# Conditioned adapter, layer normalisation and top-two multi-head expert mixture

A Trainium2 kernel in raw Bass, and a series of changes to it. Each change is traced through the code, then its result is given.

The first phase runs 16 samples through four-slot rings: the tensor engine transposes and multiplies, the scalar and vector engines evacuate PSUM, and the Pool engine adds the up-projection bias and computes the inverse deviation. It leaves high and low float32r parts of the heads in DRAM and router differences and exponentials in SBUF, and `choose_two` picks two experts per head in 14 chained steps. The second phase runs 16 pairs of units through all experts, weights them by the route, sums them, and from pair `LAG` on projects one finished sample per pair. One PSUM bank, `B_AUX`, is shared in turn by the route transposes, the head mixing and the output projection. Counting semaphores order the engines; several start at `START` so that a wait for the initial state is met.

## The inputs

The reference program's inputs, by name, type and shape:

~~~text
x: float32 [16, 256, 256]
itok_B_0_6: int32 [16]
L0_cond_down_w: float32 [8, 256, 128]
L0_cond_down_b: float32 [8, 128]
L0_cond_up_w: float32 [8, 128, 256]
L0_cond_up_b: float32 [8, 256]
L0_cond_ln_g: float32 [8, 256]
L0_cond_ln_b: float32 [8, 256]
L0_ffn_Wm: float32 [256, 256]
L0_ffn_bm: float32 [256]
L0_ffn_expert_emb: float32 [32, 16]
L0_ffn_W1: float32 [16, 32, 128]
L0_ffn_b1: float32 [16, 128]
L0_ffn_W2: float32 [16, 128, 32]
L0_ffn_b2: float32 [16, 32]
L0_ffn_Wo: float32 [256, 256]
L0_ffn_bo: float32 [256]
~~~

## The kernel

This version passes the check below.

~~~python
from contextlib import ExitStack
import concourse.bass as bass
from concourse import mybir
F32 = mybir.dt.float32
F32R = mybir.dt.float32r
I32 = mybir.dt.int32
ALU = mybir.AluOpType
ACT = mybir.ActivationFunctionType
AX_X = mybir.AxisListType.X
P = 128
SAMPLES, TOK, D = 16, 256, 256
T2 = TOK // P
CC = D // P
PROFILES, NECK = 8, 128
HEADS, HD = 8, 32
EXPERTS, HID = 16, 128
EPS = 1e-5
CHUNK = 1024
SPC = CHUNK // TOK
CHUNKS = SAMPLES // SPC
UNITS = CHUNKS * HEADS
HALF = 512
GROUPS, GE = 4, 4
HPT = P // HD
HE = HEADS * EXPERTS
RING = 4
LEAD = 6
LAG = SPC
TAIL = 3
START = 1
PROJECT_AT = (0, 3), (1, 2), (2, 1), (2, 3)
CHOOSE = 14
DOWN, UP, DB, LG, LB, UB = 0, 256, 512, 513, 515, 517
PW = UB + D
def at_least(eng, sem, value):
    if not isinstance(value, int) or value > 0:
        eng.wait_ge(sem, value)
def from_start(eng, sem, value):
    if not isinstance(value, int) or value > 0:
        eng.wait_ge(sem, value + START)
def carried(eng, ticks):
    eng.sem_inc(ticks, 1)
def build(nc, x, ids, prof, wm, bm, emb, w1, b1, w2, b2, wo, bo, ident, sel, rank, out):
    with ExitStack() as ctx:
        def sb(name, shape, dt=F32):
            return ctx.enter_context(nc.sbuf_tensor(name, shape, dt))
        def sem(name):
            return ctx.enter_context(nc.semaphore(name))
        parts_d = nc.dram_tensor("parts_scratch", (CHUNKS, HEADS, 2, HD, CHUNK), F32, kind="Internal").ap()
        route_d = nc.dram_tensor("route_scratch", (CHUNKS, HE, CHUNK), F32, kind="Internal").ap()
        mixed_d = nc.dram_tensor("mixed_scratch", (CHUNKS, HEADS * HD, CHUNK), F32, kind="Internal").ap()
        psum = ctx.enter_context(nc.psum_tensor("psum", [P, 8, HALF], F32))
        ids_s = sb("ids_s", [1, SAMPLES], I32)
        wm_s = sb("wm_s", [P, CC, D])
        bm_s = sb("bm_s", [P, CC])
        emb_s = sb("emb_s", [P, HPT * EXPERTS])
        w1_s = sb("w1_s", [P, EXPERTS, HID], F32R)
        b1_s = sb("b1_s", [P, EXPERTS])
        w2_s = sb("w2_s", [P, EXPERTS, HD])
        b2_s = sb("b2_s", [P, GROUPS])
        wo_s = sb("wo_s", [P, CC, D])
        bo_s = sb("bo_s", [P, D])
        ident_s = sb("ident_s", [P, P])
        sel_s = sb("sel_s", [P, HD])
        rank_s = sb("rank_s", [P, TOK])
        minus_half = sb("minus_half", [P, T2])
        eps_s = sb("eps_s", [P, T2])
        xin = [sb(f"xin{i}", [P, T2, D]) for i in range(RING)]
        pf = [sb(f"pf{i}", [P, PW]) for i in range(RING)]
        xb = [sb(f"xb{i}", [P, T2, D]) for i in range(2)]
        zT = sb("zT", [P, TOK])
        y = [sb(f"y{i}", [P, T2, D]) for i in range(2)]
        stats = sb("stats", [P, T2, 6])
        mv = [sb(f"mv{i}", [P, T2, 2]) for i in range(2)]
        vareps = sb("vareps", [P, T2])
        rstd = [sb(f"rstd{i}", [P, T2]) for i in range(2)]
        yn = sb("yn", [P, T2, D])
        mix_last = sb("mix_last", [P, CC, CHUNK])
        hT = [mix_last[:, i, 0:HALF].rearrange("p (c t) -> p c t", c=CC) for i in range(2)]
        xT, ynT = (mix_last[:, i, HALF:CHUNK].rearrange("p (c t) -> p c t", c=CC) for i in range(2))
        hi = [sb(f"hi{i}", [P, CC, TOK], F32R) for i in range(2)]
        lo = [sb(f"lo{i}", [P, CC, TOK], F32R) for i in range(2)]
        lmax = sb("lmax", [P, T2 * HEADS])
        ldiff = sb("ldiff", [P, SAMPLES, T2 * HE])
        prob = sb("prob", [P, SAMPLES, T2 * HE])
        t_q = sb("t_q", [P, T2 * HE])
        t_s = sb("t_s", [P, T2 * HE])
        t_one = sb("t_one", [P, T2 * HE])
        t_rest = sb("t_rest", [P, T2 * HE])
        t_two = sb("t_two", [P, T2 * HE])
        t_m = sb("t_m", [P, T2 * HEADS])
        t_z = sb("t_z", [P, T2 * HEADS])
        t_rz = sb("t_rz", [P, T2 * HEADS])
        route = sb("route", [P, T2 * HE])
        routeT = sb("routeT", [P, TOK])
        parts = [sb(f"parts{i}", [P, CHUNK], F32R) for i in range(2)]
        wb = [sb(f"wb{i}", [P, GROUPS, CHUNK]) for i in range(2)]
        hid = [sb(f"hid{i}", [P, GE, CHUNK]) for i in range(2)]
        w1_raw = hid[0][:, 0:2].rearrange("p a (e i) -> p (a e) i", i=HID)
        wout = sb("wout", [P, GROUPS, CHUNK])
        total = [sb(f"total{i}", [P, CHUNK]) for i in range(2)]
        mixed = [sb(f"mixed{i}", [P, TOK]) for i in range(2)]
        mixT = sb("mixT", [P, CC, TOK])
        xres = sb("xres", [P, T2, D])
        fin = sb("fin", [P, T2, D])
        xres_last, fin_last = xin, xb + y
        ids_loaded, head_consts, tail_consts = sem("ids_loaded"), sem("head_consts"), sem("tail_consts")
        x_loaded = [sem(f"x_loaded{i}") for i in range(RING)]
        pf_loaded = [sem(f"pf_loaded{i}") for i in range(RING)]
        parts_stored = [sem(f"parts_stored{i}") for i in range(2)]
        route_stored, mixed_stored, out_stored = sem("route_stored"), sem("mixed_stored"), sem("out_stored")
        parts_loaded, wb_loaded = sem("parts_loaded"), sem("wb_loaded")
        mixT_loaded, xres_loaded = sem("mixT_loaded"), sem("xres_loaded")
        xres_last_loaded = sem("xres_last_loaded")
        early_loaded = sem("early_loaded")
        last_loaded = [sem(f"last_loaded{i}") for i in range(SPC)]
        half_set = sem("half_set")
        sp_ticks, dve_ticks = sem("sp_ticks"), sem("dve_ticks")
        w1_high, w1_split = sem("w1_high"), sem("w1_split")
        xb_ready = sem("xb_ready")
        xT_done, xT_ready = sem("xT_done"), sem("xT_ready")
        z_done, z_ready = sem("z_done"), sem("z_ready")
        y_done, y_ready = sem("y_done"), sem("y_ready")
        stats_ready, mv_ready = sem("stats_ready"), sem("mv_ready")
        rstd_step = sem("rstd_step")
        yn_ready = sem("yn_ready")
        ynT_done, ynT_ready = sem("ynT_done"), sem("ynT_ready")
        hT_done, hT_ready = sem("hT_done"), sem("hT_ready")
        hi_ready, lo_ready = sem("hi_ready"), sem("lo_ready")
        logits_done, lmax_ready, ldiff_ready = sem("logits_done"), sem("lmax_ready"), sem("ldiff_ready")
        prob_ready = sem("prob_ready")
        choose_step = sem("choose_step")
        routeT_done, routeT_ready = sem("routeT_done"), sem("routeT_ready")
        hidden_done = sem("hidden_done")
        gelu_done = sem("gelu_done")
        expert_done = sem("expert_done")
        weighted = sem("weighted")
        summed = sem("summed")
        mixed_done, mixed_ready = sem("mixed_done"), sem("mixed_ready")
        proj_done, xres_biased, fin_ready = sem("proj_done"), sem("xres_biased"), sem("fin_ready")
        B_LOGIT, B_XT, B_YNT, B_Z, B_HT, B_Y = range(6)
        B_OUT, B_AUX = 6, 7
        def back(b, k, lag):
            return b + (k - lag) // RING, (k - lag) % RING
        def steps(step, eng, between=None):
            for k in range(RING):
                step(0, k)
            if between:
                between()
            with eng.Fori(1, SAMPLES // RING) as b:
                for k in range(RING):
                    step(b, k)
            for k in range(TAIL):
                step(SAMPLES // RING, k)
        def within(b, k):
            return not isinstance(b, int) or 0 <= RING * b + k < SAMPLES
        def choosing(b):
            return not isinstance(b, int)
        def pairs(eng, pair):
            pair(0, True, False, False)
            with eng.Fori(1, LAG) as p:
                pair(p, True, True, False)
            with eng.Fori(LAG, SAMPLES - LEAD) as p:
                pair(p, True, True, True)
            pair(SAMPLES - LEAD, False, True, True)
            with eng.Fori(SAMPLES - LEAD + 1, SAMPLES) as p:
                pair(p, False, False, True)
        def hidden_banks(k, n):
            i = (k + n) % 3
            return psum[:, 2 * i:2 * i + 2].rearrange("p b t -> p (b t)")
        block = ctx.enter_context(nc.Block())
        @block.sync
        def _(sp):
            for begun in (route_stored, mixed_stored, out_stored, *parts_stored):
                sp.sem_inc(begun, START)
            sp.dma_start(ids_s[:], ids.rearrange("(a n) -> a n", a=1)).then_inc(ids_loaded, 16)
            def load_sample(b, k):
                s = RING * b + k
                at_least(sp, xb_ready, 2 * (s - RING + 1))
                at_least(sp, xT_done, s - RING + 1)
                carried(sp, sp_ticks)
                sp.dma_start(xin[k][:], x[bass.ds(s, 1)].rearrange("a (t p) d -> p (a t) d", p=P)).then_inc(x_loaded[k], 16)
                at_least(sp, ynT_ready, 2 * (s - RING + 1))
                at_least(sp, y_done, s - RING + 1)
                carried(sp, sp_ticks)
                pid = sp.value_load(ids_s[0:1, bass.ds(s, 1)], min_val=0, max_val=PROFILES - 1)
                sp.dma_start(pf[k][:], prof[bass.ds(pid, 1)].rearrange("a p n -> (a p) n")).then_inc(pf_loaded[k], 16)
            def store_parts(b, k):
                s = RING * b + k
                for l, (ready, n, buf) in enumerate(((hi_ready, 2 * s + 2, hi), (lo_ready, s + 1, lo))):
                    sp.wait_ge(ready, n)
                    carried(sp, sp_ticks)
                    for c in range(CC):
                        dst = parts_d[bass.ds(b, 1), HPT * c:HPT * (c + 1), l, :, k * TOK:(k + 1) * TOK]
                        sp.dma_start(dst.rearrange("a h d t -> (a h) d t"),
                                     buf[k % 2][:, c, :].bitcast(F32)).then_inc(parts_stored[k % 2], 16)
            sp.wait_ge(ids_loaded, 16)
            load_sample(0, 0)
            for dst, src in ((ident_s, ident), (wm_s, wm), (bm_s, bm), (emb_s, emb)):
                sp.dma_start(dst[:], src).then_inc(head_consts, 16)
            load_sample(0, 1)
            for q in range(P // HD):
                sp.dma_start(w1_raw[HD * q:HD * (q + 1)], w1.rearrange("e d i -> d e i")).then_inc(tail_consts, 16)
            for dst, src in ((b1_s, b1), (w2_s, w2), (b2_s, b2), (wo_s, wo), (bo_s, bo), (sel_s, sel), (rank_s, rank)):
                sp.dma_start(dst[:], src).then_inc(tail_consts, 16)
            def step(b, k):
                ahead = (b, k + 2) if k < 2 else (b + 1, k - 2)
                if within(*ahead):
                    load_sample(*ahead)
                if within(*back(b, k, 3)):
                    store_parts(*back(b, k, 3))
                if choosing(b) and k >= 2:
                    store_route(2 * b + k - 4)
            def store_route(s):
                from_start(sp, routeT_ready, s + 1)
                carried(sp, sp_ticks)
                from_start(sp, route_stored, 16 * s)
                carried(sp, sp_ticks)
                dst = route_d[bass.ds(s // SPC, 1), :, bass.ds((s % SPC) * TOK, TOK)]
                sp.dma_start(dst.rearrange("a r t -> (a r) t"), routeT[:]).then_inc(route_stored, 16)
            def load_parts(u, k):
                at_least(sp, hidden_done, EXPERTS * (u - 1))
                at_least(sp, parts_loaded, 16 * u)
                carried(sp, sp_ticks)
                src = parts_d.rearrange("c h l d t -> (c h) (l d) t")[bass.ds(u, 1)]
                sp.dma_start(parts[k][:].bitcast(F32), src.to_broadcast([2, 2 * HD, CHUNK])).then_inc(parts_loaded, 16)
            def load_wb(u, k, stored):
                at_least(sp, weighted, 2 * GROUPS * (u - 1))
                at_least(sp, wb_loaded, 16 * u)
                from_start(sp, route_stored, 16 * stored)
                carried(sp, sp_ticks)
                src = route_d.rearrange("c (h j g) t -> (c h) j (g t)", h=HEADS, g=GROUPS)[bass.ds(u, 1)]
                src = src.rearrange("a j n -> j a n").to_broadcast([GE, HD, GROUPS * CHUNK])
                sp.dma_start(wb[k][:].rearrange("p g t -> p (g t)"), src).then_inc(wb_loaded, 16)
            def store_mixed(u, k):
                sp.wait_ge(mixed_ready, u + 1)
                carried(sp, sp_ticks)
                from_start(sp, mixed_stored, 16 * u)
                carried(sp, sp_ticks)
                dst = mixed_d.rearrange("c (h o) (q t) -> (c h) q o t", h=HEADS, q=HPT)[bass.ds(u, 1)]
                sp.dma_start(dst.rearrange("a q o t -> (a q) o t"), mixed[k][:]).then_inc(mixed_stored, 16)
            def load_back(s, stored):
                from_start(sp, mixed_stored, 16 * stored)
                carried(sp, sp_ticks)
                from_start(sp, proj_done, s)
                carried(sp, sp_ticks)
                src = mixed_d.rearrange("c (t r) n -> c r t n", r=P)[bass.ds(s // SPC, 1), :, :, bass.ds((s % SPC) * TOK, TOK)]
                sp.dma_start(mixT[:], src.rearrange("a r t n -> (a r) t n")).then_inc(mixT_loaded, 16)
                from_start(sp, fin_ready, s)
                carried(sp, sp_ticks)
                sp.dma_start(xres[:], x[bass.ds(s, 1)].rearrange("a (t p) d -> p (a t) d", p=P)).then_inc(xres_loaded, 16)
            def store_out(s):
                from_start(sp, fin_ready, s + 1)
                carried(sp, sp_ticks)
                sp.dma_start(out[bass.ds(s, 1)].rearrange("a (t p) d -> p (a t) d", p=P), fin[:]).then_inc(out_stored, 16)
            def last_block(b):
                for k in range(RING):
                    if k < 2:
                        load_sample(b, k + 2)
                    store_parts(*back(b, k, 3))
                    if k >= 2:
                        store_route(2 * b + k - 4)
            for k in range(RING):
                step(0, k)
            with sp.Fori(1, SAMPLES // RING - 1) as b:
                for k in range(RING):
                    step(b, k)
            last_block(SAMPLES // RING - 1)
            load_parts(0, 0)
            load_parts(1, 1)
            load_wb(0, 0, LEAD)
            for k in range(TAIL):
                step(SAMPLES // RING, k)
            for i in range(2):
                from_start(sp, parts_stored[i], 16 * 2 * CC * SAMPLES // 2)
            def pair(p, turn, project, last=False):
                first = isinstance(p, int) and p == 0
                chosen = p + LEAD - 1 if turn or first else SAMPLES
                if not first:
                    store_mixed(2 * p - 2, 0)
                    load_parts(2 * p + 1, 1)
                load_wb(2 * p + 1, 1, chosen)
                if not first:
                    store_mixed(2 * p - 1, 1)
                if project:
                    load_back(p - LAG, 2 * p)
                if not last:
                    load_parts(2 * p + 2, 0)
                if turn:
                    store_route(p - 1 + LEAD)
                if not last:
                    load_wb(2 * p + 2, 0, chosen)
                if project:
                    store_out(p - LAG)
            pair(0, False, False)
            with sp.Fori(1, LAG) as p:
                pair(p, True, False)
            with sp.Fori(LAG, SAMPLES - LEAD + 1) as p:
                pair(p, True, True)
            with sp.Fori(SAMPLES - LEAD + 1, SAMPLES - 1) as p:
                pair(p, False, True)
            for i in range(SPC):
                sp.dma_start(xres_last[i][:], x[SAMPLES - SPC + i].rearrange("(t p) d -> p t d", p=P)).then_inc(xres_last_loaded, 16)
            pair(SAMPLES - 1, False, True, last=True)
            store_mixed(UNITS - 2, 0)
            from_start(sp, mixed_stored, 16 * (UNITS - 1))
            rows = mixed_d[CHUNKS - 1].rearrange("(t r) n -> t r n", r=P)
            sp.dma_start(mix_last[:, 0], rows[0]).then_inc(early_loaded, 16)
            sp.dma_start(mix_last[0:P - HD, 1], rows[1, 0:P - HD]).then_inc(early_loaded, 16)
            sp.wait_ge(mixed_ready, UNITS)
            for i in range(SPC):
                sp.dma_start(mix_last[P - HD:P, 1, i * TOK:(i + 1) * TOK], mixed[1][HD * i:HD * (i + 1)]).then_inc(last_loaded[i], 16)
            for i in range(SPC):
                from_start(sp, fin_ready, SAMPLES - SPC + i + 1)
                sp.dma_start(out[SAMPLES - SPC + i].rearrange("(t p) d -> p t d", p=P), fin_last[i][:]).then_inc(out_stored, 16)
            from_start(sp, out_stored, 16 * SAMPLES)
        @block.gpsimd
        def _(pool):
            nc.gpsimd.memset(minus_half[:], -0.5).then_inc(half_set, 1)
            nc.gpsimd.memset(eps_s[:], EPS).then_inc(half_set, 1)
            pool.wait_ge(half_set, 2)
            def add_up_bias(b, k):
                s = RING * b + k
                pool.wait_ge(x_loaded[k], 16 * (b + 1))
                pool.wait_ge(pf_loaded[k], 16 * (b + 1))
                at_least(pool, y_ready, s - 1)
                for t in range(T2):
                    nc.gpsimd.tensor_tensor(xb[k % 2][:, t], xin[k][:, t], pf[k][:, UB:UB + D], ALU.add).then_inc(xb_ready, 1)
            def inverse_deviation(b, k):
                s = RING * b + k
                pool.wait_ge(mv_ready, 2 * s + 2)
                at_least(pool, rstd_step, 2 * s)
                nc.gpsimd.tensor_tensor(vareps[:], mv[k % 2][:, :, 1], eps_s[:], ALU.add).then_inc(rstd_step, 1)
                pool.wait_ge(rstd_step, 2 * s + 1)
                at_least(pool, yn_ready, 2 * (s - 1))
                nc.gpsimd.tensor_tensor(rstd[k % 2][:], vareps[:], minus_half[:], ALU.pow).then_inc(rstd_step, 1)
            def step(b, k):
                if within(b, k):
                    add_up_bias(b, k)
                if within(*back(b, k, 1)):
                    inverse_deviation(*back(b, k, 1))
            steps(step, pool)
            def sum_groups(u, k):
                pool.wait_ge(weighted, 2 * GROUPS * u + 4)
                at_least(pool, mixed_done, u - 1)
                nc.gpsimd.tensor_tensor(total[k][:], wout[:, 0], wout[:, 1], ALU.add).then_inc(summed, 1)
                for g in (2, 3):
                    pool.wait_ge(weighted, 2 * GROUPS * u + 2 * g + 2)
                    pool.wait_ge(summed, 3 * u + g - 1)
                    nc.gpsimd.tensor_tensor(total[k][:], total[k][:], wout[:, g], ALU.add).then_inc(summed, 1)
            def bias_residual(s, rows):
                for t in range(T2):
                    nc.gpsimd.tensor_tensor(rows[:, t], rows[:, t], bo_s[:], ALU.add).then_inc(xres_biased, 1)
            def pair(p, choose, turn, project):
                sum_groups(2 * p, 0)
                if project:
                    pool.wait_ge(xres_loaded, 16 * (p - LAG + 1))
                    bias_residual(p - LAG, xres)
                sum_groups(2 * p + 1, 1)
            pool.wait_ge(tail_consts, 16 * 11)
            pairs(pool, pair)
            pool.wait_ge(xres_last_loaded, 16 * SPC)
            for i in range(SPC):
                bias_residual(SAMPLES - SPC + i, xres_last[i])
        @block.scalar
        def _(act):
            def evacuate_xT(s):
                act.wait_ge(xT_done, s + 1)
                at_least(act, z_done, s)
                nc.scalar.activation(xT.rearrange("p c t -> p (c t)"), psum[:, B_XT], ACT.Identity).then_inc(xT_ready, 1)
            def evacuate_z(k, s):
                act.wait_ge(z_done, s + 1)
                at_least(act, y_done, s)
                nc.scalar.activation(zT[:], psum[:, B_Z, 0:TOK], ACT.Relu, bias=pf[k][:, DB:DB + 1]).then_inc(z_ready, 1)
            def scale_ynT(k, s):
                act.wait_ge(ynT_done, s + 1)
                at_least(act, hT_done, s)
                for c in range(CC):
                    nc.scalar.activation(ynT[:, c], psum[:, B_YNT, c * TOK:(c + 1) * TOK], ACT.Identity,
                                         bias=pf[k][:, LB + c:LB + c + 1], scale=pf[k][:, LG + c:LG + c + 1]).then_inc(ynT_ready, 1)
            def evacuate_hT(b, k):
                s = RING * b + k
                act.wait_ge(hT_done, s + 1)
                at_least(act, logits_done, s - 1)
                at_least(act, lo_ready, s - 1)
                from_start(act, parts_stored[k % 2], 16 * 2 * CC * (2 * b + k // 2))
                for c in range(CC):
                    nc.scalar.activation(hT[k % 2][:, c], psum[:, B_HT, c * TOK:(c + 1) * TOK], ACT.Identity,
                                         bias=bm_s[:, c:c + 1]).then_inc(hT_ready, 1)
                    nc.scalar.activation(hi[k % 2][:, c], psum[:, B_HT, c * TOK:(c + 1) * TOK], ACT.Identity,
                                         bias=bm_s[:, c:c + 1]).then_inc(hi_ready, 1)
            def exponentials(s):
                act.wait_ge(ldiff_ready, s + 1)
                dst = prob[:, bass.ds(s, 1)].rearrange("p a n -> p (a n)")
                src = ldiff[:, bass.ds(s, 1)].rearrange("p a n -> p (a n)")
                nc.scalar.activation(dst, src, ACT.Exp).then_inc(prob_ready, 1)
            def step(b, k):
                s = RING * b + k
                two, three = back(b, k, 2), back(b, k, 3)
                if within(b, k):
                    evacuate_xT(s)
                if within(*two):
                    scale_ynT(two[1], s - 2)
                if within(b, k):
                    evacuate_z(k, s)
                if within(*three):
                    exponentials(s - 3)
                if within(*two):
                    evacuate_hT(*two)
            act.wait_ge(head_consts, 16 * 4)
            steps(step, act)
            act.wait_ge(tail_consts, 16 * 11)
            def pair(p, choose, turn, project):
                for k in range(2):
                    u = 2 * p + k
                    for g in range(GROUPS):
                        for j in range(GE):
                            n, e = GE * g + j, GROUPS * j + g
                            act.wait_ge(hidden_done, EXPERTS * u + n + 1)
                            if j == 0:
                                at_least(act, expert_done, 2 * (GROUPS * u + g - 1))
                            nc.scalar.activation(hid[g % 2][:, j], hidden_banks(k, n), ACT.Gelu, bias=b1_s[:, e:e + 1]).then_inc(gelu_done, 1)
            pairs(act, pair)
        @block.vector
        def _(dve):
            for begun in (routeT_ready, fin_ready):
                dve.sem_inc(begun, START)
            def normalise(k, s):
                dve.wait_ge(rstd_step, 2 * s + 2)
                at_least(dve, ynT_done, s)
                for t in range(T2):
                    nc.vector.tensor_scalar(yn[:, t], y[k % 2][:, t], mv[k % 2][:, t, 0:1], rstd[k % 2][:, t:t + 1],
                                            ALU.subtract, ALU.mult).then_inc(yn_ready, 1)
            def logit_differences(s):
                dve.wait_ge(logits_done, s + 1)
                grouped = psum[:, B_LOGIT, 0:T2 * HE].rearrange("p (g e) -> p g e", e=EXPERTS)
                at_least(dve, ldiff_ready, s)
                nc.vector.tensor_reduce(lmax[:], grouped, AX_X, ALU.max).then_inc(lmax_ready, 1)
                dve.wait_ge(lmax_ready, s + 1)
                dst = ldiff[:, bass.ds(s, 1)].rearrange("p a (g e) -> p (a g) e", e=EXPERTS)
                nc.vector.tensor_tensor(dst, grouped, lmax[:].unsqueeze(2).to_broadcast([P, T2 * HEADS, EXPERTS]), ALU.subtract).then_inc(ldiff_ready, 1)
            def low_parts(b, k):
                s = RING * b + k
                dve.wait_ge(hT_ready, 2 * s + 2)
                dve.wait_ge(hi_ready, 2 * s + 2)
                from_start(dve, parts_stored[k % 2], 16 * 2 * CC * (2 * b + k // 2))
                nc.vector.tensor_tensor(lo[k % 2][:], hT[k % 2], hi[k % 2][:].bitcast(F32), ALU.subtract).then_inc(lo_ready, 1)
            def residual_and_statistics(k, s):
                dve.wait_ge(y_done, s + 1)
                dve.wait_ge(xb_ready, 2 * s + 2)
                nc.vector.tensor_tensor(y[k % 2][:].rearrange("p t d -> p (t d)"), psum[:, B_Y],
                                        xb[k % 2][:].rearrange("p t d -> p (t d)"), ALU.add).then_inc(y_ready, 1)
                dve.wait_ge(y_ready, s + 1)
                at_least(dve, mv_ready, 2 * s)
                for t in range(T2):
                    nc.vector.bn_stats(stats[:, t], y[k % 2][:, t]).then_inc(stats_ready, 1)
                dve.wait_ge(stats_ready, 2 * s + 2)
                carried(dve, dve_ticks)
                for t in range(T2):
                    nc.vector.bn_aggr(mv[k % 2][:, t], stats[:, t]).then_inc(mv_ready, 1)
            def by_head(t):
                return t[:].rearrange("p (g e) -> p g e", e=EXPERTS)
            def wide(t):
                return t[:].unsqueeze(2).to_broadcast([P, T2 * HEADS, EXPERTS])
            def choose_two(s, n):
                probs = prob[:, bass.ds(s, 1)].rearrange("p a n -> p (a n)")
                diff = ldiff[:, bass.ds(s, 1)].rearrange("p a n -> p (a n)")
                v = nc.vector
                if n == 0:
                    dve.wait_ge(prob_ready, s + 1)
                if n == CHOOSE - 1:
                    from_start(dve, routeT_done, s)
                if n > 0:
                    dve.wait_ge(choose_step, CHOOSE * s + n)
                if n == 0:
                    last = v.scalar_tensor_tensor(out=t_s[:], in0=diff, scalar=0.0, in1=rank_s[:], op0=ALU.is_equal, op1=ALU.mult)
                if n == 1:
                    last = v.tensor_reduce(t_m[:], by_head(t_s), AX_X, ALU.max)
                if n == 2:
                    last = v.tensor_tensor(by_head(t_one), by_head(t_s), wide(t_m), ALU.is_equal)
                if n == 3:
                    last = v.scalar_tensor_tensor(out=t_rest[:], in0=t_one[:], scalar=-1e30, in1=diff, op0=ALU.mult, op1=ALU.add)
                if n == 4:
                    last = v.tensor_reduce(t_m[:], by_head(t_rest), AX_X, ALU.max)
                if n == 5:
                    last = v.tensor_tensor(by_head(t_q), by_head(t_rest), wide(t_m), ALU.is_equal)
                if n == 6:
                    last = v.tensor_tensor(t_s[:], t_q[:], rank_s[:], ALU.mult)
                if n == 7:
                    last = v.tensor_reduce(t_m[:], by_head(t_s), AX_X, ALU.max)
                if n == 8:
                    last = v.tensor_tensor(by_head(t_two), by_head(t_s), wide(t_m), ALU.is_equal)
                if n == 9:
                    carried(dve, dve_ticks)
                    last = v.tensor_reduce(t_z[:], prob[:, bass.ds(s, 1)].rearrange("p a (g e) -> p (a g) e", e=EXPERTS), AX_X, ALU.add)
                if n == 10:
                    last = v.reciprocal(t_rz[:], t_z[:])
                if n == 11:
                    last = v.tensor_tensor(t_two[:], t_one[:], t_two[:], ALU.add)
                if n == 12:
                    last = v.tensor_tensor(t_q[:], t_two[:], probs, ALU.mult)
                if n == 13:
                    last = v.tensor_tensor(by_head(route), by_head(t_q), wide(t_rz), ALU.mult)
                last.then_inc(choose_step, 1)
            def evacuate_routeT(s):
                from_start(dve, routeT_done, s + 1)
                from_start(dve, route_stored, 16 * s)
                nc.vector.tensor_copy(routeT[:], psum[:, B_AUX, 0:TOK]).then_inc(routeT_ready, 1)
            def step(b, k):
                s = RING * b + k
                one, three = back(b, k, 1), back(b, k, 3)
                if within(*one):
                    residual_and_statistics(one[1], s - 1)
                if within(*three):
                    low_parts(*three)
                    logit_differences(s - 3)
                if within(*one):
                    normalise(one[1], s - 1)
                if choosing(b):
                    for n in range((0, 10, 20, 28, 28)[k], (0, 10, 20, 28, 28)[k + 1]):
                        choose_two(2 * b - 2 + n // CHOOSE, n % CHOOSE)
                    if k >= 2:
                        evacuate_routeT(2 * b + k - 4)
            def split_w1():
                dve.wait_ge(tail_consts, 16 * 11)
                nc.vector.tensor_copy(w1_s[:], w1_raw).then_inc(w1_high, 1)
                dve.wait_ge(w1_high, 1)
                nc.vector.tensor_tensor(w1_s[P // 2:P], w1_raw[P // 2:P], w1_s[P // 2:P].bitcast(F32), ALU.subtract).then_inc(w1_split, 1)
            steps(step, dve, between=split_w1)
            def weight(u, k, g, h):
                dve.wait_ge(expert_done, 2 * (GROUPS * u + g) + h + 1)
                if h == 0 and g == 0:
                    dve.wait_ge(wb_loaded, 16 * (u + 1))
                if h == 0:
                    at_least(dve, summed, 3 * (u - 1) + max(g, 1))
                cols = slice(h * HALF, (h + 1) * HALF)
                nc.vector.scalar_tensor_tensor(out=wout[:, g, cols], in0=psum[:, B_OUT], scalar=b2_s[:, g:g + 1],
                                               in1=wb[k][:, g, cols], op0=ALU.add, op1=ALU.mult).then_inc(weighted, 1)
            def evacuate_mixed(u, k):
                dve.wait_ge(mixed_done, u + 1)
                from_start(dve, mixed_stored, 16 * (u - 1))
                nc.vector.tensor_copy(mixed[k][:], psum[:, B_AUX, 0:TOK]).then_inc(mixed_ready, 1)
            def finish_rows(s, bank, rows, dst):
                from_start(dve, proj_done, s + 1)
                dve.wait_ge(xres_biased, 2 * s + 2)
                nc.vector.tensor_tensor(dst[:].rearrange("p t d -> p (t d)"), psum[:, bank],
                                        rows[:].rearrange("p t d -> p (t d)"), ALU.add).then_inc(fin_ready, 1)
            def pair(p, choose, turn, project):
                for k in range(2):
                    u = 2 * p + k
                    first = isinstance(p, int) and u == 0
                    for g in range(GROUPS):
                        before = None if first and g == 0 else (u, k, g - 1) if g else (u - 1, 1 - k, GROUPS - 1)
                        if project and (k, g) == (1, 3):
                            from_start(dve, out_stored, 16 * (p - LAG))
                            finish_rows(p - LAG, B_AUX, xres, fin)
                        for h in range(2):
                            if before:
                                weight(*before, h)
                            slot = (k * GROUPS + g) * 2 + h
                            if choose and slot < CHOOSE:
                                choose_two(p + LEAD, slot)
                        if (k, g) == (0, 2) and not first:
                            evacuate_mixed(u - 1, 1)
                        if turn and (k, g) == (0, 0):
                            evacuate_routeT(p - 1 + LEAD)
                        if (k, g) == (1, 3):
                            evacuate_mixed(u - 1, 0)
            pairs(dve, pair)
            for h in range(2):
                weight(UNITS - 1, 1, GROUPS - 1, h)
            evacuate_mixed(UNITS - 1, 1)
            for i in range(SPC):
                finish_rows(SAMPLES - SPC + i, i, xres_last[i], fin_last[i])
        @block.tensor
        def _(pe):
            for begun in (routeT_done, proj_done):
                pe.sem_inc(begun, START)
            def router(k, s):
                pe.wait_ge(hT_ready, 2 * s + 2)
                at_least(pe, ldiff_ready, s)
                for t in range(T2):
                    for c in range(CC):
                        at = t * HE + c * HPT * EXPERTS
                        last = nc.tensor.matmul(psum[:, B_LOGIT, at:at + HPT * EXPERTS], hT[k % 2][:, c, t * P:(t + 1) * P],
                                                emb_s[:], start=True, stop=True)
                last.then_inc(logits_done, 1)
            def turn_x(b, k, s):
                pe.wait_ge(x_loaded[k], 16 * (b + 1))
                at_least(pe, xT_ready, s)
                for t in range(T2):
                    for c in range(CC):
                        at = c * TOK + t * P
                        last = nc.tensor.transpose(psum[:, B_XT, at:at + P], xin[k][:, t, c * P:(c + 1) * P], ident_s[:])
                last.then_inc(xT_done, 1)
            def turn_yn(s):
                pe.wait_ge(yn_ready, 2 * s + 2)
                at_least(pe, ynT_ready, 2 * s)
                for t in range(T2):
                    for c in range(CC):
                        at = c * TOK + t * P
                        last = nc.tensor.transpose(psum[:, B_YNT, at:at + P], yn[:, t, c * P:(c + 1) * P], ident_s[:])
                last.then_inc(ynT_done, 1)
            def down(b, k, s):
                pe.wait_ge(xT_ready, s + 1)
                pe.wait_ge(pf_loaded[k], 16 * (b + 1))
                at_least(pe, z_ready, s)
                for c in range(CC):
                    last = nc.tensor.matmul(psum[:, B_Z, 0:TOK], pf[k][:, DOWN + c * NECK:DOWN + (c + 1) * NECK], xT[:, c],
                                            start=(c == 0), stop=(c == CC - 1))
                last.then_inc(z_done, 1)
            def project_heads(s):
                pe.wait_ge(ynT_ready, 2 * s + 2)
                at_least(pe, hT_ready, 2 * s)
                for o in range(CC):
                    for c in range(CC):
                        last = nc.tensor.matmul(psum[:, B_HT, o * TOK:(o + 1) * TOK], wm_s[:, c, o * P:(o + 1) * P], ynT[:, c],
                                                start=(c == 0), stop=(c == CC - 1))
                last.then_inc(hT_done, 1)
            def up(k, s):
                pe.wait_ge(z_ready, s + 1)
                at_least(pe, y_ready, s)
                for t in range(T2):
                    last = nc.tensor.matmul(psum[:, B_Y, t * D:(t + 1) * D], zT[:, t * P:(t + 1) * P], pf[k][:, UP:UP + D],
                                            start=True, stop=True)
                last.then_inc(y_done, 1)
            def turn_route(s):
                pe.wait_ge(choose_step, CHOOSE * (s + 1))
                from_start(pe, routeT_ready, s)
                for t in range(T2):
                    last = nc.tensor.transpose(psum[:, B_AUX, t * P:(t + 1) * P], route[:, t * HE:(t + 1) * HE], ident_s[:])
                last.then_inc(routeT_done, 1)
            def step(b, k):
                s = RING * b + k
                two, three = back(b, k, 2), back(b, k, 3)
                if within(b, k):
                    turn_x(b, k, s)
                if within(*two):
                    turn_yn(s - 2)
                if within(*three):
                    router(three[1], s - 3)
                if within(b, k):
                    down(b, k, s)
                if within(*two):
                    project_heads(s - 2)
                if within(b, k):
                    up(k, s)
                if choosing(b) and k >= 2:
                    turn_route(2 * b + k - 4)
            pe.wait_ge(head_consts, 16 * 4)
            steps(step, pe)
            pe.wait_ge(w1_split, 1)
            pe.wait_ge(prob_ready, SAMPLES)
            pe.wait_ge(tail_consts, 16 * 11)
            def hidden(u, k, n):
                e = GROUPS * (n % GE) + n // GE
                at_least(pe, gelu_done, EXPERTS * u + (n - 1 if k == 0 and n < 2 else n - 2))
                for h in range(2):
                    last = nc.tensor.matmul(hidden_banks(k, n)[:, h * HALF:(h + 1) * HALF], w1_s[:, e], parts[k][:, h * HALF:(h + 1) * HALF],
                                            start=True, stop=True)
                last.then_inc(hidden_done, 1)
            def experts(u, g, h):
                if h == 0:
                    pe.wait_ge(gelu_done, EXPERTS * u + GE * (g + 1))
                at_least(pe, weighted, 2 * (GROUPS * u + g) + h)
                for j in range(GE):
                    last = nc.tensor.matmul(psum[HD * j:HD * (j + 1), B_OUT], w2_s[:, GROUPS * j + g], hid[g % 2][:, j, h * HALF:(h + 1) * HALF],
                                            start=True, stop=True)
                last.then_inc(expert_done, 1)
            def mix(u, k):
                pe.wait_ge(summed, 3 * u + 3)
                for q in range(HPT):
                    last = nc.tensor.matmul(psum[HD * q:HD * (q + 1), B_AUX, 0:TOK], sel_s[:], total[k][:, q * TOK:(q + 1) * TOK],
                                            start=True, stop=True)
                last.then_inc(mixed_done, 1)
            def project_out(bank, t, c, mixed_rows, first_column):
                at = first_column + t * P
                last = nc.tensor.matmul(psum[:, bank, t * D:(t + 1) * D], mixed_rows[:, c, at:at + P], wo_s[:, c],
                                        start=(c == 0), stop=(c == CC - 1))
                if (t, c) == (T2 - 1, CC - 1):
                    last.then_inc(proj_done, 1)
            def pair(p, choose, turn, project):
                for k in range(2):
                    u = 2 * p + k
                    first = isinstance(p, int) and u == 0
                    pe.wait_ge(parts_loaded, 16 * (u + 1))
                    for g in range(GROUPS):
                        before = None if first and g == 0 else (u, g - 1) if g else (u - 1, GROUPS - 1)
                        for j in range(GE):
                            hidden(u, k, GE * g + j)
                            if j % 2 == 1 and before:
                                experts(*before, j // 2)
                            if (k, g, j) == (0, 2, 2) and not first:
                                from_start(pe, routeT_ready, p + LEAD if turn else SAMPLES)
                                pe.wait_ge(mixed_ready, u - 1)
                                mix(u - 1, 1)
                            if turn and (k, g, j) == (0, 0, 2):
                                pe.wait_ge(mixed_ready, u - 1)
                                turn_route(p - 1 + LEAD)
                            if project and k == 1 and (g, j) in PROJECT_AT:
                                part = PROJECT_AT.index((g, j))
                                if part == 0:
                                    pe.wait_ge(mixT_loaded, 16 * (p - LAG + 1))
                                    pe.wait_ge(mixed_ready, u - 1)
                                project_out(B_AUX, part // CC, part % CC, mixT, 0)
                            if (k, g, j) == (1, 3, 2):
                                if project:
                                    from_start(pe, fin_ready, p - LAG + 1)
                                at_least(pe, mixed_ready, u - 1)
                                mix(u - 1, 0)
            from_start(pe, routeT_ready, LEAD)
            pairs(pe, pair)
            for h in range(2):
                experts(UNITS - 1, GROUPS - 1, h)
            pe.wait_ge(mixed_ready, UNITS - 1)
            mix(UNITS - 1, 1)
            pe.wait_ge(gelu_done, EXPERTS * UNITS)
            pe.wait_ge(early_loaded, 32)
            for i in range(SPC):
                pe.wait_ge(last_loaded[i], 16)
                for t in range(T2):
                    for c in range(CC):
                        project_out(i, t, c, mix_last, i * TOK)
def kernel(x, itok_B_0_6, L0_cond_down_w, L0_cond_down_b, L0_cond_up_w, L0_cond_up_b, L0_cond_ln_g, L0_cond_ln_b,
           L0_ffn_Wm, L0_ffn_bm, L0_ffn_expert_emb, L0_ffn_W1, L0_ffn_b1, L0_ffn_W2, L0_ffn_b2, L0_ffn_Wo, L0_ffn_bo):
    import numpy as np
    import concourse.bacc as bacc
    from concourse.bass_utils import run_bass_kernel_spmd
    def tiles(a):
        return np.asarray(a).reshape(-1, P, a.shape[-1]).transpose(1, 0, 2)
    def columns(a):
        return np.asarray(a).reshape(-1, P).T
    prof = np.zeros((PROFILES, P, PW), np.float32)
    for i in range(PROFILES):
        prof[i, :, DOWN:UP] = tiles(L0_cond_down_w[i]).reshape(P, -1)
        prof[i, :, UP:DB] = L0_cond_up_w[i]
        prof[i, :, DB] = L0_cond_down_b[i]
        prof[i, :, LG:LB] = columns(L0_cond_ln_g[i])
        prof[i, :, LB:UB] = columns(L0_cond_ln_b[i])
        prof[i, :, UB:] = L0_cond_up_b[i]
    emb = np.zeros((P, HPT * EXPERTS), np.float32)
    for h in range(HPT):
        emb[HD * h:HD * (h + 1), EXPERTS * h:EXPERTS * (h + 1)] = L0_ffn_expert_emb
    arrays = {
        "x": x, "ids": itok_B_0_6, "prof": prof, "wm": tiles(L0_ffn_Wm), "bm": columns(L0_ffn_bm), "emb": emb,
        "w1": L0_ffn_W1, "b1": np.asarray(L0_ffn_b1).T, "w2": np.asarray(L0_ffn_W2).transpose(1, 0, 2),
        "b2": np.asarray(L0_ffn_b2).reshape(GE, GROUPS, HD).transpose(0, 2, 1).reshape(P, GROUPS),
        "wo": tiles(L0_ffn_Wo), "bo": np.broadcast_to(np.asarray(L0_ffn_bo), (P, D)),
        "ident": np.eye(P, dtype=np.float32), "sel": np.tile(np.eye(HD, dtype=np.float32), (GE, 1)),
        "rank": np.tile(np.arange(EXPERTS, 0, -1, dtype=np.float32), (P, TOK // EXPERTS)),
    }
    nc = bacc.Bacc("TRN2", target_bir_lowering=False, num_devices=1)
    held, args = {}, []
    for name, a in arrays.items():
        a = np.ascontiguousarray(a)
        held[f"in_{name}"] = a
        args.append(nc.dram_tensor(f"in_{name}", a.shape, mybir.dt.from_np(a.dtype), kind="ExternalInput").ap())
    out = nc.dram_tensor("out_rows", (SAMPLES, TOK, D), F32, kind="ExternalOutput").ap()
    build(nc, *args, out)
    return run_bass_kernel_spmd(nc, [held], core_ids=[0]).results[0]["out_rows"]
~~~

## The check

Each version is built for the chip and then run in the instruction-level simulator with its race detector on. The run must end, and the outputs must be finite and agree with the reference within bounds. A version can fail by a data race (a PSUM bank conflict among them), a semaphore race, a deadlock, NaN or inf, wrong values, a read of memory that it has not written, or a refusal by the build. The simulator fills memory that was never written with NaN and refuses most reads of bytes that still belong to an earlier tile.

## Change 1, to the kernel above

~~~diff
--- before.py
+++ after.py
@@ -28,7 +28,6 @@
 LAG = SPC
 TAIL = 3
 START = 1
-PROJECT_AT = (0, 3), (1, 2), (2, 1), (2, 3)
 CHOOSE = 14
 DOWN, UP, DB, LG, LB, UB = 0, 256, 512, 513, 515, 517
 PW = UB + D
@@ -470,8 +469,7 @@
                     dve.wait_ge(prob_ready, s + 1)
                 if n == CHOOSE - 1:
                     from_start(dve, routeT_done, s)
-                if n > 0:
-                    dve.wait_ge(choose_step, CHOOSE * s + n)
+                at_least(dve, choose_step, CHOOSE * s + n)
                 if n == 0:
                     last = v.scalar_tensor_tensor(out=t_s[:], in0=diff, scalar=0.0, in1=rank_s[:], op0=ALU.is_equal, op1=ALU.mult)
                 if n == 1:
@@ -551,9 +549,6 @@
                     first = isinstance(p, int) and u == 0
                     for g in range(GROUPS):
                         before = None if first and g == 0 else (u, k, g - 1) if g else (u - 1, 1 - k, GROUPS - 1)
-                        if project and (k, g) == (1, 3):
-                            from_start(dve, out_stored, 16 * (p - LAG))
-                            finish_rows(p - LAG, B_AUX, xres, fin)
                         for h in range(2):
                             if before:
                                 weight(*before, h)
@@ -564,6 +559,9 @@
                             evacuate_mixed(u - 1, 1)
                         if turn and (k, g) == (0, 0):
                             evacuate_routeT(p - 1 + LEAD)
+                        if project and (k, g) == (1, 1):
+                            from_start(dve, out_stored, 16 * (p - LAG))
+                            finish_rows(p - LAG, B_AUX, xres, fin)
                         if (k, g) == (1, 3):
                             evacuate_mixed(u - 1, 0)
             pairs(dve, pair)
@@ -673,11 +671,12 @@
                     last = nc.tensor.matmul(psum[HD * q:HD * (q + 1), B_AUX, 0:TOK], sel_s[:], total[k][:, q * TOK:(q + 1) * TOK],
                                             start=True, stop=True)
                 last.then_inc(mixed_done, 1)
-            def project_out(bank, t, c, mixed_rows, first_column):
-                at = first_column + t * P
-                last = nc.tensor.matmul(psum[:, bank, t * D:(t + 1) * D], mixed_rows[:, c, at:at + P], wo_s[:, c],
-                                        start=(c == 0), stop=(c == CC - 1))
-                if (t, c) == (T2 - 1, CC - 1):
+            def project_out(bank, t, mixed_rows, first_column):
+                for c in range(CC):
+                    at = first_column + t * P
+                    last = nc.tensor.matmul(psum[:, bank, t * D:(t + 1) * D], mixed_rows[:, c, at:at + P], wo_s[:, c],
+                                            start=(c == 0), stop=(c == CC - 1))
+                if t == T2 - 1:
                     last.then_inc(proj_done, 1)
             def pair(p, choose, turn, project):
                 for k in range(2):
@@ -697,12 +696,11 @@
                             if turn and (k, g, j) == (0, 0, 2):
                                 pe.wait_ge(mixed_ready, u - 1)
                                 turn_route(p - 1 + LEAD)
-                            if project and k == 1 and (g, j) in PROJECT_AT:
-                                part = PROJECT_AT.index((g, j))
-                                if part == 0:
+                            if project and (k, g) == (1, 1) and j >= 2:
+                                if j == 2:
                                     pe.wait_ge(mixT_loaded, 16 * (p - LAG + 1))
                                     pe.wait_ge(mixed_ready, u - 1)
-                                project_out(B_AUX, part // CC, part % CC, mixT, 0)
+                                project_out(B_AUX, j - 2, mixT, 0)
                             if (k, g, j) == (1, 3, 2):
                                 if project:
                                     from_start(pe, fin_ready, p - LAG + 1)
@@ -719,8 +717,7 @@
             for i in range(SPC):
                 pe.wait_ge(last_loaded[i], 16)
                 for t in range(T2):
-                    for c in range(CC):
-                        project_out(i, t, c, mix_last, i * TOK)
+                    project_out(i, t, mix_last, i * TOK)
 def kernel(x, itok_B_0_6, L0_cond_down_w, L0_cond_down_b, L0_cond_up_w, L0_cond_up_b, L0_cond_ln_g, L0_cond_ln_b,
            L0_ffn_Wm, L0_ffn_bm, L0_ffn_expert_emb, L0_ffn_W1, L0_ffn_b1, L0_ffn_W2, L0_ffn_b2, L0_ffn_Wo, L0_ffn_bo):
     import numpy as np
~~~

The change groups the output projection into two `project_out` calls at `(1, 1)`, moves `finish_rows` after that group's `weight` calls, and makes `choose_two` wait on `choose_step` at `n == 0` too. Two things are to be checked: whether `B_AUX` has a single user at each moment between `evacuate_mixed`, `project_out`, `finish_rows` and `mix`, and whether the `choose_step` wait at `n == 0` can always be met.

In a projecting pair, `evacuate_mixed(u - 1, 1)` at `(0, 2)` empties `B_AUX` of unit 2p - 1 and brings `mixed_ready` to 2p. `project_out` at `(1, 1)`, j = 2, waits for u - 1 = 2p. The call at j = 3 brings `proj_done` to s + 2, the value `finish_rows` waits for; its read then brings `fin_ready` to s + 2. `mix(u - 1, 0)` at `(1, 3, 2)` waits for `p - LAG` + 2, the same number. The bank passes from one user to the next.

No circle forms. The `xres_biased` count that `finish_rows` waits for needs unit 2p's `weight` calls, the last at `(1, 0)`, and the load of `xres`, which needs `mixed_ready` at 2p; both stand ahead of `finish_rows`. Between the two projections the tensor engine waits in `experts(u, 0, 1)` for `weighted` at 8u + 1, given by the h = 0 `weight` ahead of `finish_rows`.

Each `choose_two` adds 1 to `choose_step`. Samples 0 to 5 come in the loop of `step`, 28 increments for each b from 1 to 3, and samples 6 to 15 in `pair`. Step 0 of sample s waits for 14s, and exactly 14s increments belong to instructions ahead of it in the vector queue. At s = 0 the wait is for 0.

Verdict: it passes the check.

Result: the version passed the check.

## Change 2, to the kernel above

~~~diff
--- before.py
+++ after.py
@@ -470,8 +470,7 @@
                     dve.wait_ge(prob_ready, s + 1)
                 if n == CHOOSE - 1:
                     from_start(dve, routeT_done, s)
-                if n > 0:
-                    dve.wait_ge(choose_step, CHOOSE * s + n)
+                at_least(dve, choose_step, CHOOSE * s + n)
                 if n == 0:
                     last = v.scalar_tensor_tensor(out=t_s[:], in0=diff, scalar=0.0, in1=rank_s[:], op0=ALU.is_equal, op1=ALU.mult)
                 if n == 1:
~~~

The change replaces the guarded `choose_step` wait in `choose_two` with an `at_least` call made for every `n`, so that step 0 also waits for `CHOOSE * s`. Two things are to be checked: whether that wait is valid and satisfiable at step 0 of every sample, the first included, and whether each write of `t_s` at step 0 follows the previous sample's last read of it.

`at_least` drops a wait only for a Python integer that is not positive. In `step`, `choosing(b)` holds for the loop values 1 to 3, so s = `2 * b - 2 + n // CHOOSE` runs from 0 to 5 as a run-time value, and the wait at s = 0 is for 0, met at once. Those passes issue 3 x 28 = 84 steps, each ending in `last.then_inc(choose_step, 1)`. `pair(0, ...)` passes s = 6 and waits for 84; pairs 1 to 9 take samples 7 to 15. In every case the 14s increments belong to vector instructions already issued, with their own waits passed, so the count arrives.

`t_s` is written at steps 0 and 6 and read at steps 1, 2, 7 and 8. Step 8 of sample s - 1 brings `choose_step` to 14(s - 1) + 9. A count of 14s is five higher and stands for the completion of every step of that sample, so step 0 overwrites `t_s` after its last read. Inside the sample, step 6 waits for 14s + 6, which covers the read at step 2.

Verdict: it passes the check.

Result: the version passed the check.

## Change 3, on top of change 1

~~~diff
--- before.py
+++ after.py
@@ -559,9 +559,6 @@
                             evacuate_mixed(u - 1, 1)
                         if turn and (k, g) == (0, 0):
                             evacuate_routeT(p - 1 + LEAD)
-                        if project and (k, g) == (1, 1):
-                            from_start(dve, out_stored, 16 * (p - LAG))
-                            finish_rows(p - LAG, B_AUX, xres, fin)
                         if (k, g) == (1, 3):
                             evacuate_mixed(u - 1, 0)
             pairs(dve, pair)
~~~

The change removes from the vector engine's `pair` the `finish_rows` call at `(1, 1)` and the `out_stored` wait before it, leaving only the calls after `pairs`. Two things are to be checked: whether `fin_ready` reaches each value awaited by `load_back`, `store_out` and the tensor engine, and whether `fin` holds each sample's projected rows before `store_out` sends them.

`fin_ready` begins at 1. The `finish_rows` calls that remain stand after `pairs(dve, pair)`. At p = 4, sample 0, `load_back` asks for 1 and passes, `store_out` asks for 2, and so does the tensor engine at `(1, 3, 2)` through `from_start(pe, fin_ready, p - LAG + 1)`.

Here u = 9. In group 3 the tensor engine issues `experts(9, 2, 0)` at j = 1, which brings `expert_done` to 77. At j = 2 it stops before `mix`, since `fin_ready` is 1. The vector engine runs `weight(9, 1, 2, 0)` on the count of 77; the h = 1 call waits for 2 x 38 + 1 + 1 = 78. That increment comes from `experts(9, 2, 1)` at j = 3, behind the stopped wait. The increments of `fin_ready` stand behind the stopped `weight`. Each engine waits for the other: a deadlock.

The second place is faulty too: the remaining calls write `fin_last[i]`, not `fin`, so `store_out` would send a `fin` that nothing has written. Its wait for 2 is never met, so the deadlock comes first.

Verdict: it deadlocks.

Result: the version deadlocked.

~~~text
DeadlockException: Deadlock detected!
simulate(): machine quiescent with 7 timeline(s) still parked — deadlock:
  Core 0: DVE waits for PE, PE waits for DVE.
  The program has branches, so an instruction said to be still to come may never run.
  Core 0: DVE is stuck at I-3366 (TensorScalarPtr, kernel.py:535): expert_done (Sem157) is 77 and must be >= 78. PE I-4506 (Matmult, kernel.py:662) adds 1 on each pass of its loop, and PE is stuck in that loop at I-4809; 49 more instructions would add to it.
  Core 0: PE is stuck at I-4809 (EventSemaphore, just before kernel.py:668): fin_ready (Sem164) is 1 and must be >= 2. DVE I-3598 (TensorTensor, kernel.py:544) would add 1, but comes 92 instructions after I-3366, where DVE is stuck; 3 more instructions would add to it.
[cut]
~~~

## Change 4, on top of change 1

~~~diff
--- before.py
+++ after.py
@@ -469,7 +469,8 @@
                     dve.wait_ge(prob_ready, s + 1)
                 if n == CHOOSE - 1:
                     from_start(dve, routeT_done, s)
-                at_least(dve, choose_step, CHOOSE * s + n)
+                if n > 0:
+                    dve.wait_ge(choose_step, CHOOSE * s + n)
                 if n == 0:
                     last = v.scalar_tensor_tensor(out=t_s[:], in0=diff, scalar=0.0, in1=rank_s[:], op0=ALU.is_equal, op1=ALU.mult)
                 if n == 1:
~~~

The change makes the `choose_step` wait in `choose_two` conditional on `n > 0`, so that step 0 of a sample waits on `prob_ready` alone. Two things are to be checked: whether the previous sample's reads of `t_s` are known to be complete when step 0 overwrites it, and whether `choose_step` reaches `CHOOSE * (s + 1)` for `turn_route` only once `route` is written.

The last read of `t_s` is at step 8. Step 13 waits for `choose_step` at 14s + 13, and the increments issued ahead of it are exactly those of earlier samples and of steps 0 to 12, so step 8 is complete once that wait passes. Step 0 of sample s + 1 stands behind this wait in the vector engine's stream. Step 13 itself reads `t_q` and `t_rz` and writes `route`; step 0 reads `ldiff` and `rank_s` and writes `t_s`, so those two may overlap without touching each other's data.

`turn_route(s)` waits for 14(s + 1). With 14s + 13 already counted, the next increments are step 13's and then step 0's of the following sample; step 1 there waits for 14(s + 1) + 1. The Trainium skill's page "PSUM — Partial Sum Buffer" calls the VectorE queue strict FIFO and says an engine-attached update fires on completion. The increment that reaches 14(s + 1) is therefore step 13's, with `route` written. The next write of `route` waits on `routeT_done`.

Verdict: it passes the check.

Result: the version passed the check.
